# A change to a kernel

A Trainium2 kernel in raw Bass for eight cores. Each change is traced through the code before it is run; then its result is given, and at the end why.

## The inputs

From the reference program:

~~~python
kernel_name = 'mk_recurrent_d1_jaxref_r8_6a5a20'
~~~

The reference program's inputs, by name, type and shape, before any split over the cores:

~~~text
L0_attn_hidden_states: float32 [4, 1024, 256]
L0_attn_Wq: float32 [256, 2048]
L0_attn_bq: float32 [2048]
L0_attn_Wcmp: float32 [256, 1]
L0_attn_bcmp: float32 [1]
L0_attn_Wk: float32 [256, 128]
L0_attn_bk: float32 [128]
L0_attn_Wv: float32 [256, 128]
L0_attn_bv: float32 [128]
L0_attn_Wlk: float32 [256, 2048]
L0_attn_blk: float32 [2048]
L0_attn_Wlv: float32 [256, 2048]
L0_attn_blv: float32 [2048]
L0_attn_qn_w: float32 [128]
L0_attn_kn_w: float32 [128]
L0_attn_Wo: float32 [2048, 256]
L0_attn_bo: float32 [256]
L0_ffn_W1: float32 [1024, 256]
L0_ffn_W2: float32 [256, 1024]
L0_ffn_W3: float32 [1024, 256]
~~~

## The kernel

This version passes the check below. Parts that the changes do not touch are left out, as marked.

~~~python
from contextlib import ExitStack
import concourse.bass as bass
from concourse import mybir
F32, F16, BF16 = mybir.dt.float32, mybir.dt.float16, mybir.dt.bfloat16
ALU, ACT, AX = mybir.AluOpType, mybir.ActivationFunctionType, mybir.AxisListType
B, S, HID, NH, D, FF = 4, 1024, 256, 16, 128, 1024
CORES = 8
PARTS = CORES // B
P = 128
RATIO, TOPK = 4, 8
HALF = D // 4
ROT = 2 * HALF
KC = HID // P
NT = S // P
OWN = S // PARTS
QT = OWN // P
KVR = OWN + P
KT = KVR // P
KV0 = S - KVR
C = S // RATIO
# ... lines 21 to 23 left out
W = 512
TILES = NH * QT
HG = W // D
NG = NH // HG
QUADS = NG * QT
KEY, QRY = 0, 1
LAG_EXP, LAG_SEL, LAG_SCALE, LAG_TURN, LAG_PV = 1, 2, 3, 4, 5
# ... lines 31 to 36 left out
def layout(parts):
    at, out = 0, {}
    for name, width in parts:
        out[name] = (at, at + width)
        at += width
    return out, at
SM, SM_COLS = layout((("kw", D), ("qw", D), ("kws", ROT), ("qws", ROT), ("wcmp", HID), ("bcmp", 1), ("bk", D),
                      ("wkv", KC * 2 * D), ("bv", D), ("bo", HID), ("bvt", NH)))
CS, CS_COLS = layout((("ident", P), ("group", CT), ("had", P)))
BF, BF_COLS = layout((("ident", P), ("mask_l", 2 * 2 * P), ("mask_s", QT * C)))
ET = C // P
TAB_K, TAB_E, TAB_Q = 0, KT, KT + ET
TAB = KT + ET + QT
# ... lines 50 to 55 left out
        else:
            out += [(KEY, g, t + 1, QT * q - 4)]
        out += [(QRY, g, t, QT * q - 2)]
    return out
CHAIN = chain()
UNIT = {c[0:3]: n for n, c in enumerate(CHAIN)}
# ... lines 62 to 84 stand in the diff
    for m in jobs:
        jobs[m].sort(key=lambda j: (j[0] != TURN, j[0], j[1]))
# ... lines 87 to 92 stand in the diff
PLACE = {j: n for n, j in enumerate(ORDER)}
def units_at(task, m):
    return [n for n, c in enumerate(CHAIN) if c[3] - AHEAD[task] == m]
def program(nc, x, xown, wqkv, qkb, wo, w1t, w3t, w2t, small, consts, spread, tables, masks, out):
    ctx = ExitStack()
    with ctx:
# ... lines 99 to 102 left out
        def sem(name):
            return ctx.enter_context(nc.semaphore(name))
# ... lines 105 to 113 left out
        sml = sb("sml", [P, SM_COLS], F32)
# ... lines 115 to 119 left out
        ones_f = sb("ones_f", [P, P], F32)
# ... lines 121 to 126 left out
        bvh = sb("bvh", [P, NH], F32)
# ... lines 128 to 130 left out
        YB, SB, FB, RB = 3, 2, 4, 4
# ... lines 132 to 137 left out
        QB = 3
# ... lines 139 to 147 left out
        def scrap(name, rows=P):
            where, parts = (early_wof, early) if name in early else (early_w2f, also)
            return where[0:rows, parts[name][0]:parts[name][1]]
        xrow = scrap("x").rearrange("p (t h) -> p t h", t=NT)
        angles = scrap("tables").rearrange("p (t a d) -> p t a d", t=KT + ET, a=3)
        c_dot, c_lg = scrap("dot").rearrange("p (b h) -> p b h", b=2), scrap("lg")
# ... lines 154 to 173 left out
        f_a, f_g = (sml[:, SM["wkv"][0] + n * HID:SM["wkv"][0] + (n + 1) * HID] for n in range(2))
        def par(name, rows=slice(0, P)):
            a, b = SM[name]
            return sml[rows, a:b]
# ... lines 178 to 181 left out
        wkv = par("wkv").rearrange("p (k d) -> p k d", k=KC)
        def over_heads(row, n=HG):
            return row.rearrange("p (o d) -> p o d", o=1).broadcast_to([P, n, row.shape[1]])
        def per_head(col, n=HG, width=D):
            return col.rearrange("p (h o) -> p h o", o=1).broadcast_to([P, n, width])
        J = [bank("proj0"), bank("proj1"), bank("proj2")]
        SC = [bank("score0"), bank("score1")]
# ... lines 189 to 194 stand in the diff
        w_in = [sem("wq_in"), sem("wk_in"), sem("wv_in")]
        b_in = [sem("b_in0"), sem("b_in1")]
        w2_in, wo_in, xr_in, o_out = sem("w2_in"), sem("wo_in"), sem("xr_in"), sem("o_out")
        stage_in = [sem("stage_in%d" % i) for i in range(2)]
        set_done, tabk_ready, tabq_ready = sem("set_done"), sem("tabk_ready"), sem("tabq_ready")
        had_step, had_done = sem("had_step"), sem("had_done")
        stage_hi, stage_lo, bv_done = sem("stage_hi"), sem("stage_lo"), sem("bv_done")
        ln_stats, ln_aggr, ln_log, ln_rstd, xn_rows = (
            sem("ln_stats"), sem("ln_aggr"), sem("ln_log"), sem("ln_rstd"), sem("xn_rows"))
        xt_done, xth_done, xtl_done = sem("xt_done"), sem("xth_done"), sem("xtl_done")
        lg_done, lt_done, c_step, lw_sub, lw_exp, lw_done, wt_done, bd_done, ent_done, ent_copied = (
            sem("lg_done"), sem("lt_done"), sem("c_step"), sem("lw_sub"), sem("lw_exp"), sem("lw_done"),
            sem("wt_done"), sem("bd_done"), sem("ent_done"), sem("ent_copied"))
        ckv_done, ck_sq, ck_log, ck_rstd, ck_step, ck_turned, ckh_done, comp_done = (
            sem("ckv_done"), sem("ck_sq"), sem("ck_log"), sem("ck_rstd"), sem("ck_step"), sem("ck_turned"),
            sem("ckh_done"), sem("comp_done"))
        w_hi = [sem("wq_hi"), sem("wk_hi"), sem("wv_hi")]
        w_lo = [sem("wq_lo"), sem("wk_lo"), sem("wv_lo")]
        proj_done, biased, squared, summed = sem("proj_done"), sem("biased"), sem("squared"), sem("summed")
        fac_log, fac_done, q_negated = sem("fac_log"), sem("fac_done"), sem("q_negated")
        rot_parts, rotated, k_scaled = sem("rot_parts"), sem("rotated"), sem("k_scaled")
        hi_done, lo_done, v_done = sem("hi_done"), sem("lo_done"), sem("v_done")
        scores_done, scores_used, top8_done, locmax_done, max_done, exp_done = (
            sem("scores_done"), sem("scores_used"), sem("top8_done"), sem("locmax_done"), sem("max_done"),
            sem("exp_done"))
        sum_sel, den_done, sel_done, p_ready, turned, pt_ready, pv_done, ctx_done = (
            sem("sum_sel"), sem("den_done"), sem("sel_done"), sem("p_ready"), sem("turned"), sem("pt_ready"),
            sem("pv_done"), sem("ctx_done"))
        th_done, gate_done, hid_done = sem("th_done"), sem("gate_done"), sem("hid_done")
# ... lines 224 to 238 left out
        GROUPS = ((3, 4, 5, 6), (7,), (0, 1, 2))
# ... lines 240 to 248 left out
        CONTEXT_AFTER = {q * HG + HG - 1: q for q in range(QUADS)}
        paced = {nc.vector.engine: sem("dve_paced"), nc.gpsimd.engine: sem("pool_paced")}
# ... lines 251 to 254 left out
        def _(sp):
            def load_rows(n):
                a, b = ROWS[n]
                sp.dma_start(xrow[:, a:b, :],
                             x[a * P:b * P, :].rearrange("(t p) h -> p t h", p=P)).then_inc(x_in[n], 16)
            def load_weights(g, a):
                if g:
                    sp.wait_ge(w_lo[a], KC * g)
                sp.dma_start(wst[:, a, :, :].rearrange("p k d -> p (k d)"),
                             wqkv[g * P:g * P + P, a * KC * W:(a + 1) * KC * W]).then_inc(w_in[a], 16)
            def load_biases(g):
                if g >= 2:
                    sp.wait_ge(biased, UNIT[QRY, g - 2, QT - 1] + 1)
                sp.dma_start(qkb_in[:, g % 2, :, :].rearrange("p a d -> p (a d)"),
                             qkb[g * P:g * P + P, :]).then_inc(b_in[g % 2], 16)
# ... lines 270 to 288 stand in the diff
            load_weights(1, 0)
            sp.wait_ge(stage_lo, SCH)
            sp.dma_start(stg[0][:, :], w2t).then_inc(w2_in, 16)
            sp.wait_ge(ent_done, 2)
            sp.dma_start(wof[:, :, :].rearrange("p h d -> p (h d)"), wo).then_inc(wo_in, 16)
            load_weights(1, 2)
            for g in range(2, NG):
                load_biases(g)
                for a in (1, 0, 2):
                    load_weights(g, a)
            sp.wait_ge(had_step, 6)
            sp.dma_start(xio[:, :, :], xown.rearrange("(t p) h -> p t h", p=P)).then_inc(xr_in, 16)
            for t in range(QT):
                sp.wait_ge(tile_done, t + 1)
                sp.dma_start(out[t * P:t * P + P, :], xio[:, t, :]).then_inc(o_out, 16)
            sp.wait_ge(o_out, 16 * QT)
        @block.gpsimd
        def _(pool):
            def weights_low(g, a, k):
                pool.wait_ge(w_hi[a], g * KC + k + 1)
                pool.tensor_tensor(wcl[:, g % 2, a, k, :], wst[:, a, k, :], wch[:, g % 2, a, k, :],
                                   ALU.subtract).then_inc(w_lo[a], 1)
            def rotate(n):
                kind, _, j, _ = CHAIN[n]
                tab = (TAB_Q if kind == QRY else TAB_K) + j
                if n < len(UNIT):
                    pool.wait_ge(tabq_ready if kind == QRY else tabk_ready, 3)
                pool.wait_ge(biased, n + 1)
                if n >= RB:
                    pool.wait_ge(proj_done, PLACE[TURN, n - RB] + 1)
# ... lines 319 to 329 left out
            def k_scale(n):
                pool.wait_ge(fac_done, n + 1)
                pool.wait_ge(rotated, n + 1)
                to = rot[:, n % RB, :, :]
                pool.tensor_tensor(to, to, per_head(rk[:, n % FB, :]), ALU.mult).then_inc(k_scaled, 1)
            def scale(m):
# ... lines 336 to 354 left out
            def hadamard_stage(n, minus):
# ... lines 356 to 366 left out
                else:
                    pool.tensor_tensor(o[:, :, 0, :], a[:, :, 0, :], a[:, :, 1, :], ALU.add).then_inc(had_step, 1)
            def rope_tables(first, of, count, w, ws, done):
                at = slice(first, first + count)
                four = [P, count, 2, HALF]
                flat = "p t a d -> p t (a d)"
                def by_row(name):
                    return par(name)[:, 0:ROT].rearrange("p (o a d) -> p o a d", o=1, a=2).broadcast_to(four)
                cos = angles[:, of:of + count, 0:1, :].broadcast_to(four)
                pool.tensor_tensor(tabc[:, at, 0:ROT].rearrange("p t (a d) -> p t a d", a=2), cos, by_row(w),
                                   ALU.mult).then_inc(done, 1)
                pool.tensor_tensor(tabs[:, at, :].rearrange("p t (a d) -> p t a d", a=2), angles[:, of:of + count, 1:3, :],
                                   by_row(ws), ALU.mult).then_inc(done, 1)
            pool.memset(eps_c[:, 0:1], LN_EPS)
            pool.memset(eps_c[:, 1:2], RMS_EPS)
            pool.memset(eps_c[:, 2:3], RMS_EPS * D).then_inc(set_done, 1)
            pool.memset(ones_f[:, :], 1.0).then_inc(set_done, 1)
            pool.memset(prob[:, :, :], 0.0).then_inc(set_done, 1)
            for k in range(KC):
                weights_low(0, 1, k)
# ... lines 387 to 396 stand in the diff
                    if CHAIN[n][0] == KEY:
                        k_scale(n)
                for n in units_at("rotate", m):
# ... lines 400 to 406 stand in the diff
                if m in BUTTERFLY_STEPS:
                    hadamard_stage(*divmod(BUTTERFLY_STEPS.index(m), 2))
                if m in BASE_STEPS:
                    base(BASE_STEPS.index(m))
        @block.scalar
        def _(act):
            def weights_high(g, a, k):
                act.wait_ge(w_in[a], 16 * (g + 1))
                if g >= 2:
                    last = PLACE[VAL, (g - 1) * KT - 1] if a == 2 else PLACE[PROJ, UNIT[(QRY, KEY)[a], g - 2, (QT - 1, KT - 1)[a]]]
                    act.wait_ge(proj_done, last + 1)
                act.activation(wch[:, g % 2, a, k, :], wst[:, a, k, :], ACT.Copy).then_inc(w_hi[a], 1)
            def squares(n):
                act.wait_ge(biased, n + 1)
                if n >= SB:
                    act.wait_ge(summed, n - SB + 1)
                act.activation(sq[:, n % SB, :, :].rearrange("p h d -> p (h d)"),
                               y[:, n % YB, :, :].rearrange("p h d -> p (h d)"), ACT.Square).then_inc(squared, 1)
            def v_rows(n):
                act.wait_ge(proj_done, PLACE[VAL, n] + 1)
                g, j = divmod(n, KT)
                if g:
                    act.wait_ge(pv_done, keys_before(g, j))
                act.activation(vf[:, j, :, :].rearrange("p h d -> p (h d)"), bank_of(VAL, n)[:, :],
                               ACT.Copy).then_inc(v_done, 1)
            def factors(n):
                kind, g, t, _ = CHAIN[n]
                act.wait_ge(summed, n + 1)
                if kind == QRY:
                    at = (g * QT + t) % QB
                    first, to = nrq[:, at, :], rq[:, at, :]
                    act.activation(first, ss[:, n % FB, :], ACT.Ln, bias=eps_c[:, 2:3]).then_inc(fac_log, 1)
                else:
                    first = to = rk[:, n % FB, :]
                    act.activation(first, ss[:, n % FB, :], ACT.Ln, bias=eps_c[:, 1:2], scale=1.0 / D).then_inc(fac_log, 1)
                act.wait_ge(fac_log, n + 1)
                act.activation(to, first, EXP, scale=-0.5).then_inc(fac_done, 1)
            def q_negate(n):
                _, g, t, _ = CHAIN[n]
                at = (g * QT + t) % QB
                act.wait_ge(fac_done, n + 1)
                act.activation(nrq[:, at, :], rq[:, at, :], ACT.Copy, scale=-1.0).then_inc(q_negated, 1)
            def high(n):
                kind, g, j, _ = CHAIN[n]
                act.wait_ge(proj_done, PLACE[TURN, n] + 1)
                if kind == QRY:
                    q = g * QT + j
                    if q >= 2:
                        act.wait_ge(scores_done, (q - 1) * HG)
                    to = qh[:, q % 2, :, :]
                else:
                    if g:
                        act.wait_ge(scores_done, keys_before(g, j))
                    to = kh[:, :, j * P:j * P + P]
                act.activation(to, bank_of(TURN, n)[:, :].rearrange("p (h d) -> p h d", h=HG), ACT.Copy).then_inc(hi_done, 1)
            def exps(m):
# ... lines 463 to 465 left out
                act.activation(es[:, i, 0:ns], SC[i][:, 0:ns], EXP, bias=nm[:, i, 0:1],
                               scale=rq[:, q % QB, h:h + 1]).then_inc(scores_used, 1)
                act.activation(prob[:, h, C:W], sloc[:, i, :], EXP, bias=nm[:, i, 1:2],
                               scale=rq[:, q % QB, h:h + 1], accum_out=den[:, i, 1:2]).then_inc(exp_done, 1)
            def scale(m):
# ... lines 471 to 473 left out
                act.activation(prob[:, h, 0:ns], prob[:, h, 0:ns], ACT.Copy,
                               scale=rden[:, h, 0:1]).then_inc(psc_ready, 1)
# ... lines 476 to 516 left out
            def rows_high(n):
# ... lines 518 to 520 left out
                act.activation(xnh[:, k, cols], (SC, T)[g][k][:, 0:cols.stop - cols.start],
                               ACT.Copy).then_inc(xth_done, 1)
            def block_exp():
                act.wait_ge(lw_sub, 1)
                act.activation(c_lw[:, :, :], c_lw[:, :, :], EXP).then_inc(lw_exp, 1)
            def copy_entries():
                act.wait_ge(ent_done, 2)
                act.activation(c_ent[:, :, :].rearrange("p k c -> p (k c)"), T[1][:, :],
                               ACT.Copy).then_inc(ent_copied, 1)
            def compressed_squares():
                act.wait_ge(ck_step, 1)
                act.activation(scrap("sq"), scrap("y"), ACT.Square).then_inc(ck_sq, 1)
            def compressed_norms():
                act.wait_ge(ck_step, 3)
                act.activation(c_r[:, :], c_s[:, :], ACT.Ln, bias=eps_c[:, 1:2], scale=1.0 / D).then_inc(ck_log, 1)
                act.wait_ge(ck_log, 1)
                act.activation(c_r[:, :], c_r[:, :], EXP, scale=-0.5).then_inc(ck_rstd, 1)
            def compressed_high():
                act.wait_ge(ck_turned, 1)
                act.activation(ckh[:, :], T[0][:, 0:C], ACT.Copy).then_inc(ckh_done, 1)
            def plain_columns(first, count, w, done):
                act.activation(tabc[:, first:first + count, ROT:D], over_heads(par(w)[:, ROT:D], count),
                               ACT.Copy).then_inc(done, 1)
            act.wait_ge(set_done, 2)
            act.preload_act_table_set(LOG_EXP)
            norm_factors(0)
            for k in range(KC):
                weights_high(0, 1, k)
            rows_high(0)
# ... lines 550 to 575 stand in the diff
                        v_rows(n)
                    elif kind == TURN:
# ... lines 578 to 590 stand in the diff
                    if CHAIN[n][0] == QRY:
                        q_negate(n)
                if (n := PREP.get(m)) is not None:
                    staged_high(n)
                if 0 <= m - LAG_TURN < TILES:
                    turned_rows(m - LAG_TURN)
        @block.vector
        def _(dve):
            def add_bias(n):
                kind, g, j, _ = CHAIN[n]
                dve.wait_ge(b_in[g % 2], 16 * (g // 2 + 1))
                dve.wait_ge(proj_done, PLACE[PROJ, n] + 1)
                if n >= YB:
                    dve.wait_ge(squared, n - YB + 1)
                    dve.wait_ge(rotated, n - YB + 1)
                dve.tensor_tensor(y[:, n % YB, :, :].rearrange("p h d -> p (h d)"), bank_of(PROJ, n)[:, :],
                                  qkb_in[:, g % 2, int(kind == KEY), :], ALU.add).then_inc(biased, 1)
            def sum_squares(n):
                dve.wait_ge(squared, n + 1)
                dve.tensor_reduce(ss[:, n % FB, :], sq[:, n % SB, :, :], AX.X, ALU.add).then_inc(summed, 1)
            def low(n):
                kind, g, j, _ = CHAIN[n]
                dve.wait_ge(hi_done, n + 1)
                if kind == QRY:
                    q = g * QT + j
                    h, l = qh[:, q % 2, :, :], ql[:, q % 2, :, :]
                else:
                    h, l = kh[:, :, j * P:j * P + P], kl[:, :, j * P:j * P + P]
                dve.tensor_tensor(l, bank_of(TURN, n)[:, :].rearrange("p (h d) -> p h d", h=HG), h,
                                  ALU.subtract).then_inc(lo_done, 1)
# ... lines 621 to 645 left out
            def shift(m):
                (q, _, _, h), i = split_tile(m), m % 2
                dve.wait_ge(locmax_done, m + 1)
                dve.tensor_scalar(nm[:, i, :], st[:, i, 0:9:8], 0.1 * NEG, nrq[:, q % QB, h:h + 1], ALU.max,
                                  ALU.mult).then_inc(max_done, 1)
            def select(m):
# ... lines 652 to 654 left out
                dve.scalar_tensor_tensor(prob[:, h, 0:ns], marked[:, i, 0:ns], 0.5 * PICKED, es[:, i, 0:ns],
                                         ALU.is_ge, ALU.mult, accum_out=den[:, i, 0:1]).then_inc(sum_sel, 1)
            def guard(m):
                i = m % 2
                dve.wait_ge(sum_sel, m + 1)
                dve.tensor_scalar(den[:, i, :], den[:, i, :], DEN_MIN, 2.0, ALU.max, ALU.mult).then_inc(den_done, 1)
            def factors(m):
                dve.wait_ge(den_done, m + 1)
                dve.reciprocal(rden[:, m % HG, :], den[:, m % 2, :]).then_inc(sel_done, 1)
            def row_statistics(n):
                dve.wait_ge(x_in[n], 16)
                for t in GROUPS[n]:
                    dve.bn_stats(lns[:, t, :], xrow[:, t, :]).then_inc(ln_stats, 1)
                dve.wait_ge(ln_stats, sum(len(g) for g in GROUPS[:n + 1]))
                by_itself(dve)
                for t in GROUPS[n]:
                    dve.bn_aggr(lnm[:, t, :], lns[:, t, :]).then_inc(ln_aggr, 1)
            def normalise_rows(n):
                dve.wait_ge(ln_rstd, n + 1)
                for t in GROUPS[n]:
                    dve.tensor_scalar(xrow[:, t, :], xrow[:, t, :], lnm[:, t, 0:1], lnr[:, t:t + 1], ALU.subtract,
                                      ALU.mult).then_inc(xn_rows, 1)
            def rows_low(n):
                g, k = divmod(n, KC)
                dve.wait_ge(xth_done, n + 1)
# ... lines 680 to 692 stand in the diff
                return v.rearrange("c (o t) -> c o t", o=1).broadcast_to([CT, RATIO, NT])
            def logits_less_maxima():
                dve.wait_ge(lt_done, 1)
                dve.tensor_scalar(c_lw[:, :, :].rearrange("c r t -> c (r t)"), X[0:CT, LG], par("bcmp", slice(0, CT)),
                                  None, ALU.add).then_inc(c_step, 1)
                dve.wait_ge(c_step, 1)
                dve.tensor_reduce(c_gm[:, :], by_entry, AX.X, ALU.max).then_inc(c_step, 1)
                dve.wait_ge(c_step, 2)
                dve.tensor_tensor(c_lw[:, :, :], c_lw[:, :, :], over_block(c_gm[:, :]),
                                  ALU.subtract).then_inc(lw_sub, 1)
            def block_weights():
                dve.wait_ge(lw_exp, 1)
                dve.tensor_reduce(c_gs[:, :], by_entry, AX.X, ALU.add).then_inc(c_step, 1)
                dve.wait_ge(c_step, 3)
                dve.reciprocal(c_gr[:, :], c_gs[:, :]).then_inc(c_step, 1)
                dve.wait_ge(c_step, 4)
                dve.tensor_tensor(c_lw[:, :, :], c_lw[:, :, :], over_block(c_gr[:, :]), ALU.mult).then_inc(lw_done, 1)
            def block_diagonal():
                dve.wait_ge(wt_done, 1)
                dve.tensor_tensor(c_bd[:, :, :], X[:, WT].rearrange("p (t o) -> p t o", o=1).broadcast_to([P, NT, CT]),
                                  cst("group").rearrange("p (o c) -> p o c", o=1).broadcast_to([P, NT, CT]),
                                  ALU.mult).then_inc(bd_done, 1)
            ends = slice(KVR, TAB)
# ... lines 716 to 721 stand in the diff
                                  ALU.add).then_inc(ck_step, 1)
            def rotate_entries():
                dve.wait_ge(ck_sq, 1)
                dve.tensor_reduce(c_s[:, :], c_sq[:, :, :], AX.X, ALU.add).then_inc(ck_step, 1)
                dve.wait_ge(tabk_ready, 3)
                dve.tensor_tensor(c_t1[:, :, :], c_y[:, :, :], tabc[:, TAB_E:TAB_E + ET, :], ALU.mult).then_inc(ck_step, 1)
                pairs = "p e (a d) -> p e a d"
                halves = c_y[:, :, 0:ROT].rearrange(pairs, a=2)
                dve.tensor_tensor(c_t2[:, :, :].rearrange(pairs, a=2), halves[:, :, ::-1, :],
                                  tabs[:, TAB_E:TAB_E + ET, :].rearrange(pairs, a=2), ALU.mult).then_inc(ck_step, 1)
                dve.wait_ge(ck_step, 5)
                dve.tensor_tensor(c_t1[:, :, 0:ROT], c_t1[:, :, 0:ROT], c_t2[:, :, :], ALU.add).then_inc(ck_step, 1)
                dve.wait_ge(ck_rstd, 1)
                dve.wait_ge(ck_step, 6)
                dve.tensor_tensor(c_t1[:, :, :], c_t1[:, :, :], per_head(c_r[:, :], ET), ALU.mult).then_inc(ck_step, 1)
            def compressed_low():
                dve.wait_ge(ckh_done, 1)
                dve.tensor_tensor(ckl[:, :], T[0][:, 0:C], ckh[:, :], ALU.subtract).then_inc(comp_done, 1)
            def hidden(n):
                bank_ = bank_of(FFU, n)
# ... lines 742 to 744 left out
                dve.tensor_tensor(f_a[:, :], f_th[:, n % 2, :], bank_[:, 0:HW], ALU.mult).then_inc(gate_done, 1)
                dve.wait_ge(gate_done, n + 1)
                if n >= FC and n % FC == 0:
                    dve.wait_ge(proj_done, PLACE[DOWN, n // FC * HT - 1] + 1)
                dve.tensor_tensor(hid[:, n % FC, :], f_a[:, :], bank_[:, HW:2 * HW], ALU.mult).then_inc(hid_done, 1)
            def gating(t):
                dve.wait_ge(fth_done, t + 1)
                dve.scalar_tensor_tensor(gate[:, t, :], bank_of(DOWN, t)[:, 0:HID], FWHT_SCALE, f_g[:, :], ALU.mult,
                                         ALU.mult).then_inc(y_done, 1)
            def attention_sum(n):
# ... lines 755 to 758 left out
                before = sums[:, t, :] if g else par("bo")
                dve.tensor_tensor(sums[:, t, :], bank_of(WOUT, n)[:, 0:HID], before, ALU.add).then_inc(s_done, 1)
            def last_share(t):
# ... lines 762 to 764 left out
                dve.tensor_tensor(f_z[:, t, :], bank_of(WOUT, n)[:, 0:HID], gate[:, t, :], ALU.mult).then_inc(s_done, 1)
            def result(t):
                dve.wait_ge(s_done, (NG - 1) * QT + t + 1)
                dve.wait_ge(base_done, t + 1)
                dve.tensor_tensor(xio[:, t, :], f_z[:, t, :], xio[:, t, :], ALU.add).then_inc(tile_done, 1)
            row_statistics(0)
# ... lines 771 to 783 stand in the diff
                if new:
                    top8(m)
                if sel:
                    guard(m - LAG_SEL)
                if new:
                    mark(m)
                if sel:
# ... lines 791 to 802 stand in the diff
                    elif kind == TURN:
                        low(n)
                    elif kind in (FFU, DOWN):
                        {FFU: hidden, DOWN: gating}[kind](n)
                    elif kind == WOUT:
                        if n < (NG - 1) * QT:
                            attention_sum(n)
# ... lines 810 to 822 stand in the diff
                    context(q)
        @block.tensor
        def _(pe):
            def split_product(out_, lhs, rhs, start, stop):
                pairs = ((lhs[0], rhs[0]), (lhs[0], rhs[1]), (lhs[1], rhs[0]))
                for n, (l, r) in enumerate(pairs):
                    ins = pe.matmul(out_, l, r, start=start and n == 0, stop=stop and n == 2)
                return ins
            def project(n):
                kind, g, j, _ = CHAIN[n]
                bank_ = turn_of(PROJ, n)
                a, tile = (1, j) if kind == KEY else (0, j + 1)
                if g == 0:
                    pe.wait_ge(xtl_done, 2 * KC if tile == KT - 1 else KC)
                pe.wait_ge(w_lo[a], KC * (g + 1))
                rows = slice(tile * P, tile * P + P)
                for k in range(KC):
                    ins = split_product(bank_[:, :], (xnh[:, k, rows], xnl[:, k, rows]),
                                        (wch[:, g % 2, a, k, :], wcl[:, g % 2, a, k, :]), k == 0, k == KC - 1)
                ins.then_inc(proj_done, 1)
            def project_values(n):
                g, j = divmod(n, KT)
# ... lines 845 to 851 left out
            def turn_heads(n):
                kind, g, j, _ = CHAIN[n]
                bank_ = turn_of(TURN, n)
                if kind == KEY:
                    pe.wait_ge(k_scaled, k_count(g, j))
                else:
                    pe.wait_ge(rotated, n + 1)
                for h in range(HG):
                    ins = pe.matmul(bank_[:, h * P:h * P + P], rot[:, n % RB, h, :], ident, start=(h == 0),
                                    stop=(h == HG - 1), is_transpose=True)
                ins.then_inc(proj_done, 1)
            def scores(m):
                (q, g, t, h), i = split_tile(m), m % 2
                ns = sparse_cols(t)
                if h == 0:
                    pe.wait_ge(lo_done, UNIT[QRY, g, t] + 1)
                if m >= 2:
                    pe.wait_ge(scores_used, m - 1)
                qs = (qh[:, q % 2, h, :], ql[:, q % 2, h, :])
                split_product(SC[i][:, 0:ns], qs, (ckh[:, 0:ns], ckl[:, 0:ns]), True, False)
                pe.matmul(SC[i][:, 0:ns], identb[:, :], mask_s[:, t, 0:ns], start=False, stop=True)
                keys = slice(t * P, t * P + 2 * P)
                split_product(SC[i][:, C:W], qs, (kh[:, h, keys], kl[:, h, keys]), True, True).then_inc(scores_done, 1)
# ... lines 875 to 885 left out
            def values(m):
# ... lines 887 to 892 left out
                jobs = (cvf[:, 0, :], cvf[:, 1, :], vf[:, t, h, :], vf[:, t + 1, h, :])
# ... lines 894 to 898 left out
            def turn_rows(n):
                g, k = divmod(n, KC)
                pe.wait_ge(xn_rows, sum(len(q) for q in GROUPS[:g + 1]))
# ... lines 902 to 904 left out
            def turn_logits():
                pe.wait_ge(lg_done, NT)
                for r in range(RATIO):
                    ins = pe.matmul(X[0:CT, r * NT:r * NT + NT], cs[:, CS["ident"][0] + r:CS["ident"][1]:RATIO],
                                    c_lg[:, :], start=True, stop=True)
                ins.then_inc(lt_done, 1)
            def weights_by_row():
                pe.wait_ge(spread_in, 16)
                pe.wait_ge(lw_done, 1)
                for r in range(RATIO):
                    ins = pe.matmul(X[:, WT], c_spread[:, r * P:r * P + P], c_lw[:, r, :], start=(r == 0),
                                    stop=(r == RATIO - 1))
                ins.then_inc(wt_done, 1)
            def entries(tiles):
                pe.wait_ge(bd_done, 1)
                for t in tiles:
                    for k in range(KC):
                        a = k * C + t * CT
                        ins = pe.matmul(T[1][:, a:a + CT], xrow[:, t, k * P:k * P + P], c_bd[:, t, :], start=True,
                                        stop=True)
# ... lines 925 to 930 stand in the diff
                                        start=(k == 0), stop=(k == KC - 1))
                ins.then_inc(ckv_done, 1)
            def turn_compressed():
                pe.wait_ge(ck_step, 7)
                for e in range(ET):
                    ins = pe.matmul(T[0][:, e * P:e * P + P], c_t1[:, e, :], ident, start=(e == 0), stop=(e == ET - 1),
                                    is_transpose=True)
                ins.then_inc(ck_turned, 1)
            def turn_of(kind, n):
                place = PLACE[kind, n]
                if place >= len(J):
                    before, k = ORDER[place - len(J)]
                    done = {PROJ: biased, TURN: lo_done, VAL: v_done, HAD: had_done, FFU: hid_done, DOWN: y_done,
# ... lines 944 to 946 left out
            def hadamard(n):
                bank_ = turn_of(HAD, n)
# ... lines 949 to 963 left out
            def down(t):
                bank_ = turn_of(DOWN, t)
# ... lines 966 to 971 left out
            def attention_out(q):
                bank_ = turn_of(WOUT, q)
                pe.wait_ge(ctx_done, q + 1)
                if q == 0:
                    pe.wait_ge(wo_in, 16)
                for h in range(HG):
# ... lines 978 to 1015 stand in the diff
                    turn(m - LAG_TURN)
                if 0 <= m + 1 < TILES:
                    scores(m + 1)
def shape_constants(part):
    import numpy as np
# ... lines 1021 to 1023 left out
    where = np.concatenate([rows[KV0:], rows[RATIO - 1::RATIO]]).astype(f4)
    ang = (where[:, None] * inv[None, :]).astype(f4).astype(np.float64)
    cos, sin = np.cos(ang), np.sin(ang)
    tables = np.stack([cos, -sin, sin], 1).astype(f4).reshape(KT + ET, P, 3 * HALF).transpose(1, 0, 2).reshape(P, -1)
# ... lines 1028 to 1055 left out
def kernel(**inputs):
# ... lines 1057 to 1066 left out
    wkv = np.stack([a("Wk").reshape(KC, P, D), a("Wv").reshape(KC, P, D)], 2).transpose(1, 0, 2, 3).reshape(P, -1)
# ... lines 1068 to 1093 left out
~~~

## The check

Each version is built for the chip and then run in the instruction-level simulator with its race detector on. The run must end, and the outputs must be finite and agree with the reference within bounds. A version can fail by a data race, a semaphore race, a deadlock, NaN or inf, wrong values, a read of memory that it has not written, or a refusal by the build. The simulator fills memory that was never written with NaN and refuses most reads of bytes that still belong to an earlier tile.

## Change 1, to the kernel above

~~~diff
--- before.py
+++ after.py
@@ -62,23 +62,24 @@
 AHEAD = {"project": 5, "square": 4, "rotate": 4, "sum": 3, "factor": 2, "scale": 1, "turn": 0}
 VSTEP = (1, 2, 6, 10, 14)
 SPLIT_HI = {(0, 0): -12, (0, 1): -11, (1, 0): -14, (1, 1): -13, (2, 0): -6, (2, 1): -5}
-START, LAST = -10, TILES + LAG_PV + 1
+START, LAST = -1, TILES + LAG_PV + 1
 PROJ, TURN, VAL, HAD, FFU, DOWN, WOUT = range(7)
 HALVES = 2
 HW = OWN // HALVES
 HT = HW // P
-STEPS = {HAD: (22, 23, 24, 25), DOWN: (28, 32, 59, 62),
-         FFU: (3, 6, 9, 12, 15, 18, 21, 24, 34, 37, 40, 43, 46, 49, 52, 55),
+STEPS = {HAD: (24, 25, 26, 27), DOWN: (31, 33, 60, 62),
+         FFU: (8, 11, 14, 17, 20, 23, 26, 29, 36, 39, 42, 45, 48, 51, 54, 57),
          WOUT: tuple(QT * q + 10 for q in range(QUADS - 1)) + (LAST - 1,)}
-BUTTERFLY_STEPS = (5, 8, 11, 14, 17, 19)
+BUTTERFLY_STEPS = (9, 12, 15, 18, 20, 22)
 BASE_STEPS = (56, 57, 61, 64)
-PREP_STEPS = ((-8, -7, -6, -5), (-4, -3, -2, -1))
+PREP_STEPS = ((0, 1, 2, 3), (4, 5, 6, 7))
 WARM = 22
 def timetable():
     jobs = {m: [] for m in range(START, LAST)}
     for n, (_, _, _, ready) in enumerate(CHAIN):
-        jobs[ready].append((TURN, n))
-        jobs[ready - AHEAD["project"]].append((PROJ, n))
+        for kind, m in ((TURN, ready), (PROJ, ready - AHEAD["project"])):
+            if m >= 0:
+                jobs[m].append((kind, n))
     for g in range(NG):
         for j in range(KT):
             jobs[g * QT * HG + VSTEP[j]].append((VAL, g * KT + j))
@@ -87,6 +88,7 @@
     for kind, steps in STEPS.items():
         for n, m in enumerate(steps):
             jobs[m].append((kind, n))
+    jobs[START] = [(PROJ, 0), (PROJ, 1), (PROJ, 2), (TURN, 0), (TURN, 1), (PROJ, 3), (TURN, 2), (PROJ, 4), (PROJ, 5)]
     return jobs
 JOBS = timetable()
 ORDER = [j for m in sorted(JOBS) for j in JOBS[m]]
@@ -189,6 +191,7 @@
         T = [bank("turn0"), bank("turn1")]
         X = bank("context")
         LG, WT = slice(0, RATIO * NT), slice(RATIO * NT, RATIO * NT + NT)
+        late_in = sem("late_in")
         consts_in, small_in, tables_in, spread_in, masks_in = (
             sem("consts_in"), sem("small_in"), sem("tables_in"), sem("spread_in"), sem("masks_in"))
         x_in = [sem("x_in0"), sem("x_in1"), sem("x_in2")]
@@ -270,19 +273,21 @@
             def load_staged(n):
                 src, _, _, buf = STAGED[n]
                 sp.dma_start(stg[buf][:, :], src).then_inc(stage_in[n], 16)
+            late = SM["wkv"][0]
             load_rows(0)
             sp.dma_start(cs[:, :], consts).then_inc(consts_in, 16)
+            load_weights(0, 1)
             load_rows(1)
             load_rows(2)
-            load_weights(0, 1)
+            sp.dma_start(sml[:, 0:late], small[:, 0:late]).then_inc(small_in, 16)
             sp.dma_start(scrap("tables"), tables).then_inc(tables_in, 16)
-            sp.dma_start(sml[:, :], small).then_inc(small_in, 16)
             load_biases(0)
             load_weights(0, 0)
             sp.dma_start(c_spread, spread).then_inc(spread_in, 16)
-            load_staged(0)
+            sp.dma_start(sml[:, late:SM_COLS], small[:, late:SM_COLS]).then_inc(late_in, 16)
             sp.dma_start(mask_words[:, :], masks).then_inc(masks_in, 16)
             load_weights(0, 2)
+            load_staged(0)
             load_staged(1)
             load_biases(1)
             load_weights(1, 1)
@@ -387,10 +392,20 @@
             pool.wait_ge(tables_in, 16)
             pool.wait_ge(small_in, 16)
             rope_tables(TAB_K, 0, KT + ET, "kw", "kws", tabk_ready)
+            rotate(0)
             for k in range(KC):
                 weights_low(0, 0, k)
+            rotate(1)
+            k_scale(0)
             rope_tables(TAB_Q, 1, QT, "qw", "qws", tabq_ready)
-            for m in range(START, LAST):
+            k_scale(1)
+            rotate(2)
+            rotate(3)
+            k_scale(3)
+            for k in range(KC):
+                weights_low(0, 2, k)
+            rotate(4)
+            for m in range(LAST):
                 if 0 <= m - LAG_SCALE < TILES:
                     scale(m - LAG_SCALE)
                 for n in units_at("scale", m):
@@ -400,7 +415,7 @@
                     rotate(n)
                 for (a, k), at in SPLIT_HI.items():
                     for g in range(NG):
-                        if (g or a == 2) and m == g * QT * HG + at + 1:
+                        if g and m == g * QT * HG + at + 1:
                             weights_low(g, a, k)
                 if (n := PREP.get(m)) is not None:
                     staged_low(n)
@@ -550,26 +565,45 @@
             rows_high(1)
             norm_factors(1)
             norm_factors(2)
+            act.wait_ge(small_in, 16)
+            plain_columns(TAB_K, KT + ET, "kw", tabk_ready)
+            squares(0)
+            for k in range(KC):
+                weights_high(0, 0, k)
             rows_high(2)
             rows_high(3)
-            act.wait_ge(small_in, 16)
-            plain_columns(TAB_K, KT + ET, "kw", tabk_ready)
+            squares(1)
+            plain_columns(TAB_Q, QT, "qw", tabq_ready)
+            factors(0)
+            block_exp()
+            factors(1)
+            act.wait_ge(late_in, 16)
+            act.activation(bvh[:, :], par("bvt"), ACT.Copy, scale=0.5).then_inc(bv_done, 1)
+            squares(2)
+            copy_entries()
+            high(0)
+            factors(2)
+            compressed_squares()
+            high(1)
+            compressed_norms()
+            squares(3)
+            q_negate(2)
             for k in range(KC):
-                weights_high(0, 0, k)
-            plain_columns(TAB_Q, QT, "qw", tabq_ready)
-            act.activation(bvh[:, :], par("bvt"), ACT.Copy, scale=0.5).then_inc(bv_done, 1)
-            for m in range(START, LAST):
+                weights_high(0, 2, k)
+            compressed_high()
+            high(2)
+            factors(3)
+            squares(4)
+            for m in range(LAST):
                 if 0 <= m - LAG_SCALE < TILES:
                     scale(m - LAG_SCALE)
                 if 0 <= m - LAG_EXP < TILES:
                     exps(m - LAG_EXP)
-                if m == -9:
-                    block_exp()
                 for n in units_at("factor", m):
                     factors(n)
                 for (a, k), at in SPLIT_HI.items():
                     for g in range(NG):
-                        if (g or a == 2) and m == g * QT * HG + at:
+                        if g and m == g * QT * HG + at:
                             weights_high(g, a, k)
                 for kind, n in JOBS[m]:
                     if kind == VAL:
@@ -578,13 +612,6 @@
                         high(n)
                     elif kind in (HAD, FFU, DOWN):
                         {HAD: hadamard_rows, FFU: hidden_gate, DOWN: output_gate}[kind](n)
-                if m == -6:
-                    copy_entries()
-                    compressed_squares()
-                if m == -5:
-                    compressed_norms()
-                if m == -4:
-                    compressed_high()
                 for n in units_at("square", m):
                     squares(n)
                 for n in units_at("factor", m):
@@ -680,13 +707,14 @@
                 cols = slice(0, W) if g == 0 else slice(W, KVR)
                 dve.tensor_tensor(xnl[:, k, cols], (SC, T)[g][k][:, 0:cols.stop - cols.start], xnh[:, k, cols],
                                   ALU.subtract).then_inc(xtl_done, 1)
-            def row_logits():
+            def row_logits(first, last):
                 dve.wait_ge(small_in, 16)
-                dve.wait_ge(xn_rows, NT)
-                for t in range(NT):
-                    if t >= 2:
-                        dve.wait_ge(lg_done, t - 1)
-                    dve.tensor_tensor_reduce(c_dot[:, t % 2, :], xrow[:, t, :], par("wcmp"), 1.0, 0.0, ALU.mult, ALU.add,
+                dve.wait_ge(xn_rows, last)
+                for n in range(first, last):
+                    t = (n + GROUPS[0][0]) % NT
+                    if n >= 2:
+                        dve.wait_ge(lg_done, n - 1)
+                    dve.tensor_tensor_reduce(c_dot[:, n % 2, :], xrow[:, t, :], par("wcmp"), 1.0, 0.0, ALU.mult, ALU.add,
                                              c_lg[:, t:t + 1]).then_inc(lg_done, 1)
             by_entry = c_lw[:, :, :].rearrange("c r t -> c t r")
             def over_block(v):
@@ -716,6 +744,7 @@
             two = "p a b -> p (a b)"
             def compressed_rows():
                 dve.wait_ge(ckv_done, 1)
+                dve.wait_ge(late_in, 16)
                 rows = SC[0][:, :].rearrange("p (e d) -> p e d", e=ET)
                 dve.tensor_tensor(c_y[:, :, :], rows[:, :, 0:D], over_heads(par("bk"), ET), ALU.add).then_inc(ck_step, 1)
                 dve.tensor_tensor(cvf[:, :, :], rows[:, :, D:2 * D], over_heads(par("bv"), ET),
@@ -771,13 +800,36 @@
             normalise_rows(0)
             row_statistics(1)
             row_statistics(2)
+            row_logits(0, 2)
             rows_low(0)
             rows_low(1)
             normalise_rows(1)
             normalise_rows(2)
+            add_bias(0)
+            row_logits(2, 5)
+            add_bias(1)
+            row_logits(5, NT)
             rows_low(2)
             rows_low(3)
-            for m in range(START, LAST):
+            sum_squares(0)
+            logits_less_maxima()
+            sum_squares(1)
+            block_weights()
+            add_bias(2)
+            block_diagonal()
+            low(0)
+            sum_squares(2)
+            compressed_rows()
+            low(1)
+            rotate_entries()
+            add_bias(3)
+            compressed_low()
+            low(2)
+            sum_squares(3)
+            add_bias(4)
+            sum_squares(4)
+            add_bias(5)
+            for m in range(LAST):
                 sel, new = 0 <= m - LAG_SEL < TILES, 0 <= m < TILES
                 if sel:
                     select(m - LAG_SEL)
@@ -791,12 +843,6 @@
                     factors(m - LAG_SEL)
                 if new:
                     shift(m)
-                if m == -9:
-                    block_weights()
-                if m == -8:
-                    block_diagonal()
-                if m == -6:
-                    compressed_rows()
                 for kind, n in JOBS[m]:
                     if kind == PROJ:
                         add_bias(n)
@@ -810,13 +856,6 @@
                         else:
                             last_share(n % QT)
                             result(n % QT)
-                if m == -10:
-                    row_logits()
-                    logits_less_maxima()
-                if m == -5:
-                    rotate_entries()
-                if m == -4:
-                    compressed_low()
                 for n in units_at("sum", m):
                     sum_squares(n)
                 if (q := CONTEXT_AFTER.get(m - LAG_PV)) is not None:
@@ -925,6 +964,7 @@
                 ins.then_inc(ent_done, 1)
             def compressed_rows():
                 pe.wait_ge(ent_copied, 1)
+                pe.wait_ge(late_in, 16)
                 for e in range(ET):
                     for k in range(KC):
                         ins = pe.matmul(SC[0][:, e * 2 * D:(e + 1) * 2 * D], c_ent[:, k, e * P:e * P + P], wkv[:, k, :],
@@ -978,38 +1018,41 @@
                     ins = pe.matmul(bank_[:, 0:HID], ctx_f[:, q % 2, h, :], wof[:, q // QT * HG + h, :], start=(h == 0),
                                     stop=(h == HG - 1))
                 ins.then_inc(proj_done, 1)
-            def keep_warm(n):
+            def keep_warm(n, where=SC[1]):
                 for _ in range(n):
-                    pe.matmul(SC[1][:, 0:P], ones_f[:, :], ones_f[:, :], start=True, stop=True)
+                    pe.matmul(where[:, 0:P], ones_f[:, :], ones_f[:, :], start=True, stop=True)
             pe.wait_ge(set_done, 2)
             keep_warm(WARM)
             pe.wait_ge(consts_in, 16)
             for n in range(KC):
                 turn_rows(n)
-            pe.wait_ge(xtl_done, KC)
-            keep_warm(3)
+            keep_warm(10, T[1])
+            pe.wait_ge(set_done, 3)
+            project(0)
+            project(1)
             for n in range(KC, 2 * KC):
                 turn_rows(n)
-            pe.wait_ge(set_done, 3)
-            for m in range(START, LAST):
-                if m == -1:
-                    pe.wait_ge(comp_done, 1)
-                    pe.wait_ge(masks_in, 16)
+            turn_logits()
+            keep_warm(3)
+            weights_by_row()
+            project(2)
+            entries(range(0, NT // 2))
+            entries(range(NT // 2, NT))
+            turn_heads(0)
+            compressed_rows()
+            turn_heads(1)
+            project(3)
+            turn_compressed()
+            turn_heads(2)
+            project(4)
+            project(5)
+            pe.wait_ge(comp_done, 1)
+            pe.wait_ge(masks_in, 16)
+            scores(0)
+            for m in range(LAST):
                 for kind, n in JOBS[m]:
                     {PROJ: project, TURN: turn_heads, VAL: project_values, HAD: hadamard, FFU: up, DOWN: down,
                      WOUT: attention_out}[kind](n)
-                if m == -10:
-                    turn_logits()
-                if m == -9:
-                    weights_by_row()
-                if m == -8:
-                    entries(range(0, NT // 2))
-                if m == -7:
-                    entries(range(NT // 2, NT))
-                if m == -6:
-                    compressed_rows()
-                if m == -4:
-                    turn_compressed()
                 if 0 <= m - LAG_PV < TILES:
                     values(m - LAG_PV)
                 if 0 <= m - LAG_TURN < TILES:
~~~

### Trace

1. The hunks, in order.
 - Constants: START becomes -1; STEPS, BUTTERFLY_STEPS and PREP_STEPS move later. The TURN/PROJ filter is `m >= 0`, and `jobs[START]` holds a fixed list of nine jobs.
 - New semaphore `late_in`. SP reorders its loads and splits `sml` at column `SM["wkv"][0]`.
 - Pool, ACT and DVE: steps m<0 become straight-line prologues. `row_logits(first, last)` runs in ranges with a rotated t.
 - DVE and PE `compressed_rows` gain `late_in` waits.
 - PE: `keep_warm(n, where)` may write T[1]; the prologue is written out and calls `scores(0)`.

2. Is every prologue unit run once? The printed chain rule gives, for group 0, QRY 0 ready at -2, then KEY 2 at 0, QRY 1 at 2, KEY 3 at 4, QRY 2 at 6. With keys 0 and 1 first these are units 2 to 6.
 - PROJ m = ready-5: unit 5 lands at -1 and unit 6 at 1, so PROJ 0..5 are prologue. TURN 3 is at 0, so TURN 0..2 are prologue. The list holds exactly these.
 - square and rotate (ahead 4): unit 5 is at 0, so 0..4 are prologue; both are listed.
 - sum (3): unit 5 is at 1; `sum_squares` 0..4 are present.
 - factor (2): unit 4 is at 0; `factors` 0..3 and `q_negate(2)` are present.
 - scale (1): keys 0, 1 and 3 are present.
 - Weights (0,2,k) high and low are present; for g=1 the earliest SPLIT_HI step is 16-14=2. The count closes.

3. Places and banks. The sort precedes `jobs[START] = ...`, so ORDER is P0,P1,P2,T0,T1,P3,T2,P4,P5, which is what PE issues. The `turn_of` waits are: T0 biased 1; T1 biased 2; P3 biased 3; T2 lo_done 1; P4 lo_done 2; P5 biased 4; then T3 lo_done 3. DVE increments `biased` and `lo_done` in unit order, so these counts mean the right units.

4. Does `keep_warm(10, T[1])` hit a reader? Nothing has used T[1] yet; the next writer is `turn_rows(3)` on PE. The Trainium skill's TensorE page says matmuls start and complete in program order. The later `keep_warm(3)` writes SC[1], read by `rows_high(1)` and `rows_low(1)`. `project(0)` waits `xtl_done` KC=2 first, so both reads are over. Closed.

5. Other PSUM reuse. `entries` writes T[1] after `bd_done`; DVE issues `rows_low(3)` before `block_diagonal`, and `rows_low(3)` waits for `xth_done` 4. DVE's queue is FIFO, so both readers have finished. PE `compressed_rows` writes SC[0], read by rows 0, already closed by xtl_done. `turn_compressed` writes T[0] after `ck_step` 7, later in DVE order than `rows_low(2)`. X[:, WT] follows `lw_done`, after the X LG read. `scores(0)` reuses SC[0] after `comp_done`, which follows DVE's SC[0] reads. Safe.

6. The split of `sml`. Columns before wkv hold kw, qw, kws, qws, wcmp, bcmp and bk; those readers wait small_in (pool ropes, ACT plain columns, DVE logits). After it: wkv is read by PE after `late_in`; bv by DVE after `late_in`; bo by DVE later than that; bvt by ACT after `late_in`. The f_a write comes at FFU m>=8, long after `ckv_done`. The two DMAs write disjoint columns on separate semaphores. No unsynchronised read remains.

7. `row_logits`. Does a wait on xn_rows=last match rotated t? GROUPS order is 3,4,5,6,7,0,1,2 and t=(n+3)%8. Range (0,2) takes t=3,4 after 2; (2,5) takes 5,6,7 after 5; (5,8) takes 0,1,2 after 8. c_dot slot n%2 waits lg_done n-1, so n-2 is finished: n=2 waits 1, n=7 waits 6. PE waits 8. Correct.

8. Is there a deadlock cycle?
 - P0 needs w_lo[1] and xtl 2, both early. add_bias(0) releases squares(0) and rotate(0); rotate(0) needs tabk_ready 3, and ACT's plain columns precede squares(0). Pool then makes w_lo[0].
 - `turn_rows` 2,3 need xn_rows 5, normalised before add_bias(0). ACT rows_high(2,3) follow; DVE logits give lg 8; lt_done, lw_sub; ACT has passed factors(0); block_exp; lw_done after sum(1); wt_done.
 - P2 gives biased 3; bd_done, entries, copy_entries. T0 needs k_scaled 1: fac_done 1 is there. high(0), low(0); squares(2) precedes sum(2) and factors(2).
 - compressed_rows gives ck_step 1 and ACT squares; T1, high(1), low(1), rotate_entries with ck_rstd, giving 7. P3 is before `turn_compressed`, so add_bias(3) is met and squares(3) passes, then compressed_high.
 - T2 needs rotated 3: pool rotate(2) needs biased 3 and tabq_ready. high(2), low(2), sum(3), factors(3), k_scale(3), w_lo[2]. P4, add_bias(4), squares(4), sum(4), P5. rotate(4) waits proj_done 4. No cycle.

9. Ring slots. add_bias(3,4,5) wait squared and rotated 1,2,3. squares(2,3,4) wait summed 1,2,3. sum(4) reuses ss slot 0 after squared 5, later on ACT than factors(0). factors(5) reuses rk slot 1; its chain passes add_bias(5), which waits rotated 3, issued after k_scale(1). Whether the detector takes Pool order as completion order is not printed, though k_scale(1) is also forced by k_scaled 2 → T1 → high(1) on ACT. Closed.

10. Later steps. PREP ends at 7 and FFU starts at 8. SP waits stage_lo SCH (pool m=3) after load_weights(1,0), which ACT needs at m=4; weights (1,2) are needed at 10. The first-half FFU ends at 29, DOWN is 31,33, and FFU 8 at 36 needs DOWN 1. The second half ends at 57, DOWN 60,62, with base at 61,64. Butterflies end at 22 and HAD starts at 24. Bodies of `staged_high`, `base` and `up` are left out; the printed order only moves them later.

11. Scrap under wof: the wo load still waits ent_done 2 and follows the stage_lo wait. row_logits precedes ent_done.

12. The forecast is a pass. The riskiest access is the warming and entries write into T[1], closed by PE order and `bd_done` after `rows_low(3)`. The residual doubt is the left-out aliases.

Verdict before the run: it passes the check (chance of passing: 82 in 100).

### Result

The version passed the check. It also gave the right result on a Trainium2 chip.

## Why change 1 passed

A near version deadlocked:

~~~text
DeadlockException: Deadlock detected!
simulate(): machine quiescent with 24 timeline(s) still parked — deadlock:
  core 0 I-160: parked on SemWait { wait: SyncWait { sync_type: semaphore, id: 165, ant_name: Some("fac_done"), wait_mode: sem_ge_imm, wait_value: Some(4), wait_reg: None }, receive_overhead_ns: 8 }
  core 0 I-2110: parked on SemWait { wait: SyncWait { sync_type: semaphore, id: 170, ant_name: Some("hi_done"), wait_mode: sem_ge_imm, wait_value: Some(3), wait_reg: None }, receive_overhead_ns: 7 }
[cut]
~~~

From that version to this one:

~~~diff
--- before.py
+++ after.py
@@ -592,6 +592,6 @@
                 weights_high(0, 2, k)
             compressed_high()
+            high(2)
             factors(3)
-            high(2)
             squares(4)
             for m in range(LAST):
~~~

The fragile place is the hand-written order on the ACT and DVE queues, each served in program order. ACT now issues `high(2)` and then `factors(3)`. DVE issues `low(2)` and then `sum_squares(3)`. `low(2)` waits for `hi_done` 3, which `high(2)` supplies. `factors(3)` waits for `summed` 4, which `sum_squares(3)` supplies. With `high(2)` first the chain runs forward: `turn_heads(2)`, `high(2)`, `low(2)`, `sum_squares(3)`, `factors(3)`, then `k_scale(3)` on Pool.

The near version had the same calls with `factors(3)` ahead of `high(2)`. ACT then stood at `summed` 4, `high(2)` behind it never ran, DVE stood in `low(2)`, and `sum_squares(3)` behind that never ran. The message fits: `hi_done` 3 is likely `low(2)`, and `fac_done` 4 is likely Pool's `k_scale(3)`, a victim of the same cycle. The wait on `summed` is not in the part shown.

The deciding rule comes from the code's own waits, with the strict FIFO queues of ScalarE and VectorE from the Trainium skill's PSUM page: a producer must not stand behind a wait that needs its own result. The other waits have their suppliers earlier too, such as `turn_heads(2)` needing only `rotated` 3 and `lo_done` 1.

The trace in hindsight. The forecast was right. Step 8 decided it: it writes the order "high(2), low(2), sum(3), factors(3), k_scale(3)", exactly the chain that the near version broke, though it does not single that pair out as the tight spot. One clause of step 10 is false: it says that the printed order only moves `staged_high`, `base` and `up` later, but `BASE_STEPS` is unchanged, so `base` keeps its steps. The verdict does not turn on it. Recounted: the nine jobs of `jobs[START]`, the `turn_of` waits of step 3, the `lg_done` waits of step 7, and `proj_done` 4 for `rotate(4)` all agree with the code. Steps 10 and 11 rest partly on left-out lines, the bodies moved by the new step lists and the scrap aliases; the passing run settles both for the simulator. The pair of step 9 does not by itself settle whether the detector takes Pool order as completion order, the doubt in that step, because the chain through `k_scaled` 2 that the step names orders `k_scale(1)` either way.

To carry over. When a stepped loop is unrolled into separate straight-line prologues per engine, check each adjacent pair on one in-order queue: the earlier call's wait must not depend, through another engine's queue order, on the later call.
